# A change to a kernel

A Trainium2 kernel in raw Bass. Each change is traced through the code before it is run; then its result is given, and at the end why.

## The inputs

From the reference program:

~~~python
kernel_name = 'mk_decoder_postln_d4_seqx_r4_2c54ce'
~~~

The reference program's inputs, by name, type and shape:

~~~text
x: float32 [8, 256, 256]
ctx_1024: float32 [8, 120, 256]
fside_SxS2_0: float32 [256, 120]
mask_BxSxS2_ik1: int32 [8, 256, 120]
mask_BxS2_if0: int32 [8, 120]
L0_attn_Wq: float32 [256, 256]
L0_attn_bq: float32 [256]
L0_attn_Wk: float32 [256, 256]
L0_attn_bk: float32 [256]
L0_attn_Wv: float32 [256, 256]
L0_attn_bv: float32 [256]
L0_attn_Wo: float32 [256, 256]
L0_attn_bo: float32 [256]
L0_xattn_Wq: float32 [256, 256]
L0_xattn_bq: float32 [256]
L0_xattn_Wk: float32 [256, 256]
L0_xattn_bk: float32 [256]
L0_xattn_Wv: float32 [256, 256]
L0_xattn_bv: float32 [256]
L0_ffn_Wg: float32 [256, 8]
L0_ffn_W_in: float32 [8, 256, 1024]
L0_ffn_W_out: float32 [8, 512, 256]
L1_attn_w_lqkv: float32 [128, 384]
L1_attn_b_lqkv: float32 [384]
L1_attn_w_gqkv: float32 [128, 384]
L1_attn_b_gqkv: float32 [384]
L1_attn_w_comp: float32 [1024, 256]
L1_attn_b_comp: float32 [256]
L1_attn_w_lproj: float32 [128, 128]
L1_attn_b_lproj: float32 [128]
L1_attn_w_gproj: float32 [128, 128]
L1_attn_b_gproj: float32 [128]
L1_attn_w_gate: float32 [256, 2]
L1_attn_b_gate: float32 [2]
L1_xattn_WQ: float32 [16, 256, 16]
L1_xattn_WK: float32 [16, 256, 16]
L1_xattn_WV: float32 [16, 256, 16]
L1_xattn_WO: float32 [256, 256]
L1_ffn_weight: float32 [256, 256]
L1_ffn_bias: float32 [256]
L2_attn_proj_w: float32 [256, 768]
L2_attn_proj_b: float32 [768]
L2_attn_filter_time: float32 [2, 1, 512, 256]
L2_xattn_Wq: float32 [256, 256]
L2_xattn_bq: float32 [256]
L2_xattn_Wk: float32 [256, 256]
L2_xattn_bk: float32 [256]
L2_xattn_Wv: float32 [256, 256]
L2_xattn_bv: float32 [256]
L2_xattn_random_weights: float32 [256, 256]
L2_xattn_random_bias: float32 [256]
L2_ffn_router_W: float32 [256, 15]
L2_ffn_router_b: float32 [15]
L2_ffn_sW1: float32 [256, 256]
L2_ffn_sb1: float32 [256]
L2_ffn_sW2: float32 [256, 256]
L2_ffn_sb2: float32 [256]
L2_ffn_eW1: float32 [15, 256, 256]
L2_ffn_eb1: float32 [15, 256]
L2_ffn_eW2: float32 [15, 256, 256]
L2_ffn_eb2: float32 [15, 256]
L3_attn_Wq: float32 [256, 256]
L3_attn_bq: float32 [256]
L3_attn_Wk: float32 [256, 256]
L3_attn_bk: float32 [256]
L3_attn_Wv: float32 [256, 2048]
L3_attn_bv: float32 [2048]
L3_attn_gamma: float32 [256]
L3_attn_beta: float32 [256]
L3_xattn_Wq: float32 [256, 256]
L3_xattn_Wk: float32 [256, 256]
L3_xattn_Wv: float32 [256, 256]
L3_xattn_gq: float32 [16]
L3_xattn_bq: float32 [16]
L3_xattn_gk: float32 [16]
L3_xattn_bk: float32 [16]
L3_xattn_Wp: float32 [256, 256]
L3_xattn_bp: float32 [256]
L3_ffn_wqkv: float32 [2, 256, 1536]
L3_ffn_q_scale: float32 [2, 64]
L3_ffn_k_scale: float32 [2, 64]
L3_ffn_wo: float32 [2, 512, 256]
L3_ffn_ln_g: float32 [2, 256]
L3_ffn_ln_b: float32 [2, 256]
L3_ffn_w1: float32 [2, 256, 1364]
L3_ffn_b1: float32 [2, 1364]
L3_ffn_w2: float32 [2, 682, 256]
L3_ffn_b2: float32 [2, 256]
~~~

## The kernel

This version passes the check below. Parts that the changes do not touch are left out, as marked.

~~~python
from contextlib import ExitStack, contextmanager
import numpy as np
import concourse.bass as bass
from concourse import mybir
F32 = mybir.dt.float32
BF16 = mybir.dt.bfloat16
I32 = mybir.dt.int32
U32 = mybir.dt.uint32
ALU = mybir.AluOpType
ACT = mybir.ActivationFunctionType
AX = mybir.AxisListType
P = 128
B, L, D = 8, 256, 256
LC = 120
T = B * L
TILES = T // P
GROUP = 2 * L
GROUPS = T // GROUP
GT = GROUP // P
GC = 2 * LC
KT = D // P
# ... lines 22 to 26 left out
    S = Names()
    S.x_copied = sem("x_copied")
    S.qk_done = sem("qk_done")
    S.q_stored = sem("q_stored")
    S.k_stored = sem("k_stored")
    S.v_done = sem("v_done")
    S.v_stored = sem("v_stored")
    S.scores_done = sem("scores_done")
    S.max_done = sem("max_done")
    S.probs_done = sem("probs_done")
    S.probsT_done = sem("probsT_done")
    S.probsT_stored = sem("probsT_stored")
    S.out_done = sem("out_done")
    S.out_stored = sem("out_stored")
    S.oT_done = sem("oT_done")
    S.oT_stored = sem("oT_stored")
    S.y_done = sem("y_done")
    S.residual_done = sem("residual_done")
    S.var_done = sem("var_done")
    S.rstd_done = sem("rstd_done")
    S.norm_done = sem("norm_done")
    S.xT_done = sem("xT_done")
    S.vector_step = sem("vector_step")
    S.scalar_step = sem("scalar_step")
    S.pool_step = sem("pool_step")
    S.aux_done = sem("aux_done")
    S.aux_stored = sem("aux_stored")
    S.hid_done = sem("hid_done")
    S.hid_stored = sem("hid_stored")
    S.outT_stored = sem("outT_stored")
    S.out_turned = sem("out_turned")
    S.k_normed = sem("k_normed")
    S.x_normed = sem("x_normed")
    S.x_in_used = sem("x_in_used")
    S.x_tok_stored = sem("x_tok_stored")
    S.pair0_stored = sem("pair0_stored")
    S.pair1_stored = sem("pair1_stored")
    S.side_added = sem("side_added")
    S.xT_stored = sem("xT_stored")
    S.back0_stored = sem("back0_stored")
    S.back1_stored = sem("back1_stored")
    S.q_done = sem("q_done")
    S.k_done = sem("k_done")
    S.q_squared = sem("q_squared")
    S.k_squared = sem("k_squared")
    S.q_summed = sem("q_summed")
    S.k_summed = sem("k_summed")
    S.rq_done = sem("rq_done")
    S.rk_done = sem("rk_done")
    S.q_rotated = sem("q_rotated")
    S.k_straight = sem("k_straight")
    S.q_turned = sem("q_turned")
    S.k_turned = sem("k_turned")
    S.stats_done = sem("stats_done")
    S.mean_done = sem("mean_done")
    S.y_added = sem("y_added")
    S.gk_done = sem("gk_done")
    S.gk_stored = sem("gk_stored")
    S.gv_done = sem("gv_done")
    S.gv_stored = sem("gv_stored")
    S.cg_done = sem("cg_done")
    S.cg_stored = sem("cg_stored")
    S.sums_done = sem("sums_done")
    S.table_done = sem("table_done")
    S.slot_done = sem("slot_done")
    S.hot_done = sem("hot_done")
    S.share_done = sem("share_done")
    S.shareT_done = sem("shareT_done")
    S.shareT_stored = sem("shareT_stored")
    S.row_turned = sem("row_turned")
    S.row_stored = sem("row_stored")
    S.inner_done = sem("inner_done")
    S.inner_stored = sem("inner_stored")
    S.back_summed = sem("back_summed")
    S.blank_done = sem("blank_done")
    S.pre_stats = sem("pre_stats")
    S.pre_mean = sem("pre_mean")
    S.pre_var = sem("pre_var")
    S.pre_rstd = sem("pre_rstd")
    S.pre_normed = sem("pre_normed")
    S.mu_done = sem("mu_done")
    S.xc_stored = sem("xc_stored")
    S.sq_stored = sem("sq_stored")
    S.spread_done = sem("spread_done")
    S.root_done = sem("root_done")
    S.inverse_done = sem("inverse_done")
    S.xc_scaled = sem("xc_scaled")
    S.xn_stored = sem("xn_stored")
    S.gelu_done = sem("gelu_done")
    S.bias_added = sem("bias_added")
    S.k_rounded = sem("k_rounded")
    S.gate_stored = sem("gate_stored")
    S.zeros_done = sem("zeros_done")
    S.gate_done = sem("gate_done")
    return S, [S.x_copied, S.gate_done], 93
SPEC = {
    0: [("wq", 2, 256), ("wk", 2, 256), ("wv", 2, 256), ("wo", 2, 256), ("bq", 1, 2), ("bk", 1, 2),
        ("bv", 1, 256), ("bo", 1, 256)],
    1: [("wq", 2, 256), ("wk", 2, 256), ("wv", 2, 256), ("bq", 1, 2), ("bk", 1, 2), ("bv", 1, 256)],
    2: [("w_in", 16, 1024), ("w_out", 32, 256), ("wg", 2, 8)],
    3: [("lq", 1, 128), ("lk", 1, 128), ("lv", 1, 128), ("gq", 1, 128), ("gk", 1, 128), ("gv", 1, 128),
# ... lines 128 to 144 left out
HIGH = 24592
PLACE = {0: 0, 1: HIGH, 2: 0, 3: HIGH, 4: 0, 5: HIGH, 6: 0, 7: HIGH, 8: 0, 9: 17984, 10: 0, 11: 4096}
WEIGHT_WORDS = 28208
WORK_WORDS = 14544
def words(stage):
    return sum(tiles * cols for _, tiles, cols in SPEC[stage])
def weights_of(K, stage):
    at, out = PLACE[stage], {}
    assert at + words(stage) <= WEIGHT_WORDS, (stage, at + words(stage))
    for name, tiles, cols in SPEC[stage]:
        view = K.weights[:, at:at + tiles * cols].rearrange("p (k c) -> p k c", k=tiles)
# ... lines 156 to 160 left out
        self.K, self.at = K, 0
# ... lines 162 to 165 left out
        view = self.K.work[:, self.at:self.at + size]
# ... lines 167 to 177 left out
def turn(nc, K):
    with nc.Block(no_gpsimd_drain=True) as block:
        yield block
    new_turn(nc, K)
def start_weights(sp, K, stage):
    at = PLACE[stage]
    sp.dma_start(K.weights[:, at:at + words(stage)], K.packed[stage]).then_inc(K.weights_loaded, 16)
def weights_are_in(engine, K, stage):
    engine.wait_ge(K.weights_loaded, 16 * (K.stages.index(stage) + 1))
def follow_weights(sp, K, stage):
    weights_are_in(sp, K, stage)
    if K.stages.index(stage) + 1 < len(K.stages):
        start_weights(sp, K, K.stages[K.stages.index(stage) + 1])
def load_weights(nc, K, stage, first=lambda sp: None):
    with turn(nc, K) as block:
        @block.sync
        def _(sp):
            first(sp)
            follow_weights(sp, K, stage)
def mm(nc, out, pairs):
    for i, (lhsT, rhs) in enumerate(pairs):
        ins = nc.tensor.matmul(out, lhsT, rhs, start=(i == 0), stop=(i == len(pairs) - 1))
    return ins
class Chain:
    def __init__(self, engine, semaphore, done=0):
        self.engine, self.semaphore, self.done = engine, semaphore, done
# ... lines 204 to 209 left out
def copy_half(nc, copy, K, xs, g, k):
    copy(xs[:, k, :], K.x_feat[:, k, bass.ds(g * GROUP, GROUP)]).then_inc(K.S.x_copied, 1)
def tail_buffers(K, A, xn=None):
    t = Names()
    t.r = A(GT, D)
    t.xn = A(GT, D) if xn is None else xn
    t.stats = A(GT, 6)
    t.mv = A(GT, 2)
    t.rstd = A(GT)
    return t
def tail_vector(nc, v, K, t, g, y=None, residual=None, whole=None, before=0, round=0, bank=0):
    S = K.S
# ... lines 222 to 231 left out
def add_x(nc, v, K, t, g, y, p, round=0):
    v.wait_ge(K.S.y_done, GT * round + 2 * p + 2)
    nc.vector.tensor_tensor(t.r[:, 2 * p:2 * p + 2, :], y(p), K.x_tok[:, bass.ds(g * GT + 2 * p, 2), :], ALU.add
                            ).then_inc(K.S.residual_done, 2)
def pair_statistics(nc, v, K, t, p, before):
    S = K.S
# ... lines 238 to 245 left out
def normalise_tiles(nc, v, K, t, g, round=0, bank=0):
    S = K.S
# ... lines 248 to 256 left out
    late = Names()
    def vector(v):
        if make_r:
            make_r(v, g)
        for p in range(GT // 2):
            pair_statistics(nc, v, K, t, p, 0)
        normalise_tiles(nc, v, K, t, g, 0, bank)
# ... lines 264 to 266 left out
    late.vector, late.stored = vector, stored
    late.pool = lambda p: tail_pool(nc, p, K, t)
    late.tensor = lambda pe: tail_tensor(nc, pe, K, t, bank=bank)
    late.scalar = lambda a: tail_scalar(nc, a, K, t, g, bank=bank)
    late.sync = lambda sp: load(sp, g)
    late.used = lambda v: v.wait_ge(K.S.norm_done, TAIL_STEPS)
    return late
def run_late(nc, K, t, body, bank, make_r=None, load=lambda sp, g: None):
# ... lines 275 to 282 left out
        def _(sp):
            last.sync(sp)
        @block.gpsimd
        def _(p):
            last.pool(p)
        @block.tensor
        def _(pe):
            last.tensor(pe)
        @block.scalar
        def _(a):
            last.scalar(a)
        @block.vector
        def _(v):
            last.vector(v)
def tail_pool(nc, pool, K, t, round=0):
# ... lines 298 to 302 left out
def tail_tensor(nc, pe, K, t, before=0, bank=0):
# ... lines 304 to 306 left out
def turn_pair(nc, K, x, p, bank=0):
# ... lines 308 to 323 left out
LAG = 3
# ... lines 325 to 452 left out
def tail_buffers2(A):
    t = Names()
    t.stats, t.mv, t.rstd = A(2, 2, 6), A(2, 2, 2), A(2, 2)
    return t
# ... lines 457 to 468 left out
def batch_power(nc, p, K, t, b):
    n = b % 2
    p.wait_ge(K.S.var_done, b + 1)
    nc.gpsimd.tensor_tensor(t.rstd[:, n, :], t.rstd[:, n, :], K.minus_half[:, 0:2], ALU.pow).then_inc(K.S.rstd_done, 1)
def batch_normalise(nc, v, K, t, b):
    v.wait_ge(K.S.rstd_done, b + 1)
    for i in range(2):
        x = K.x_tok[:, 2 * b + i, :]
        ins = nc.vector.tensor_scalar(x, x, t.mv[:, b % 2, i, 0:1], t.rstd[:, b % 2, i:i + 1], ALU.subtract, ALU.mult)
    ins.then_inc(K.S.x_normed, 1)
def batch_turn(nc, pe, K, b, bank):
    pe.wait_ge(K.S.x_normed, b + 1)
    for k in range(KT):
        for i in range(2):
            ins = nc.tensor.transpose(K.bank[bank][:, (2 * k + i) * P:(2 * k + i + 1) * P],
                                      K.x_tok[:, 2 * b + i, k * P:(k + 1) * P], K.ident[:])
    ins.then_inc(K.S.xT_done, 1)
def batch_store(copy, eng, K, b, bank):
    eng.wait_ge(K.S.xT_done, b + 1)
    copy(K.x_feat[:, :, b * L:(b + 1) * L], K.bank[bank][:, :].rearrange("p (k t) -> p k t", k=KT)
         ).then_inc(K.S.xT_stored, 1)
def at_step(t, every, count):
    return t // every if t >= 0 and t % every == 0 and t // every < count else None
def heads_out(nc, K, A, weight, X, Z, least=None):
    S = K.S
    c = Names()
    H, HD, QUADS = 16, 16, 4
# ... lines 496 to 524 left out
    def turn_x(pe, b):
        batch_turn(nc, pe, K, b, Z)
# ... lines 527 to 556 left out
    def residual(v, b):
        x2 = K.x_tok[:, 2 * b:2 * b + 2, :]
        v.wait_ge(S.y_done, b + 1)
        nc.vector.tensor_tensor(x2, x2, K.bank[Z][:, :].rearrange("p (i d) -> p i d", i=2), ALU.add
                                ).then_inc(S.residual_done, 1)
        batch_statistics(nc, v, K, tail, b)
# ... lines 563 to 570 left out
def linear_attention(nc, K):
    W, S, A = weights_of(K, 0), K.S, Arena(K)
    H, HD = 16, 16
# ... lines 574 to 791 left out
    def residual(i):
        v.wait_ge(S.y_done, 2 * i + 2)
        v.wait_ge(S.gate_done, gates + i + 1)
        nc.vector.tensor_tensor(t.r[:, 2 * i:2 * i + 2, :], y(i).rearrange("p (i d) -> p i d", i=2),
                                t.r[:, 2 * i:2 * i + 2, :], ALU.add).then_inc(S.residual_done, 2)
# ... lines 797 to 806 left out
    def project(pe, w, b, keys):
        x, width = (K.ctx_feat[:, :, b * LC:(b + 1) * LC], LC) if keys else (K.x_feat[:, :, b * L:(b + 1) * L], L)
        for m in range(KT):
            ins = mm(nc, K.bank[c.KEYS if keys else c.Q][:, m * width:(m + 1) * width],
                     [(w[:, k, m * P:(m + 1) * P], x[:, k, :]) for k in range(KT)])
        ins.then_inc(S.k_done if keys else S.q_done, 1)
# ... lines 813 to 842 left out
    def turn_x(pe, b):
        if b:
            pe.wait_ge(S.xT_stored, b)
        batch_turn(nc, pe, K, b, c.X)
# ... lines 847 to 902 left out
        def _(sp):
            sp.dma_start(mask, K.mask.rearrange("(i p) k -> p i k", p=P)).then_inc(K.mask_loaded, 16)
            follow_weights(sp, K, 1)
# ... lines 906 to 1000 left out
def mixture_top2(nc, K):
    W, S, A = weights_of(K, 2), K.S, Arena(K)
    E, TOP, HT, ROW, SETS = 8, 2, 4, 258, 3
# ... lines 1004 to 1006 left out
    ALL = TOP * TILES * E
    PARTS = [(e, first, n) for e in range(E) for first, n in ((0, 3), (3, EACH - 3))]
    GROUPED, RING = len(PARTS), 4
# ... lines 1010 to 1298 left out
def local_global_attention(nc, K):
    W, S, A = weights_of(K, 3), K.S, Arena(K)
    H, HD = 8, 16
# ... lines 1302 to 1331 left out
        def _(sp):
            follow_weights(sp, K, 3)
# ... lines 1334 to 1359 left out
    with turn(nc, K) as block:
        @block.sync
        def _(sp):
            fill = K.rows_in.rearrange("(n p) c -> p n c", p=P)
            for k in range(KT):
                sp.dma_start(fill[:, :, k * P:(k + 1) * P], K.ident[:].unsqueeze(1).broadcast_to([P, 62, P])
                             ).then_inc(K.rows_cleared, 16)
            sp.dma_start(fill[:, :, D:D + 2], K.blank[:].unsqueeze(1).broadcast_to([P, 62, 2])
                         ).then_inc(K.rows_cleared, 16)
        @block.gpsimd
        def _(p):
            for b in range(B):
                batch_power(nc, p, K, tail, b)
        @block.tensor
        def _(pe):
# ... lines 1375 to 1440 left out
            def products(u):
# ... lines 1442 to 1450 left out
                for i in range(1 if b is None else 2):
                    for s, h in enumerate(heads(u)):
                        rows = slice(32 * (h % 4), 32 * (h % 4) + 32)
# ... lines 1454 to 1496 left out
            def turn_x(b):
                pe.wait_ge(S.cg_stored, min(b // 2 + 2, GROUPS))
                if b:
                    pe.wait_ge(S.xT_stored, b)
                batch_turn(nc, pe, K, b, YX)
# ... lines 1502 to 1529 left out
        def _(a):
# ... lines 1531 to 1584 left out
            def gates(g):
# ... lines 1586 to 1611 left out
        def _(v):
# ... lines 1613 to 1646 left out
            def normalise(n):
                tiles = 1 if batch_of_unit(2 * n) is None else 2
                e, half = divmod(n, 2)
# ... lines 1650 to 1693 left out
            def residual(b):
                for n in range(2):
                    for c in range(2):
                        x = K.x_tok[:, 2 * b + n, c * P:(c + 1) * P]
                        i = 2 * (b % 2) + n
                        ins = nc.vector.scalar_tensor_tensor(out=x, in0=both[:, b % 2, n, c * P:(c + 1) * P],
                                                             scalar=gate[:, i, c:c + 1], in1=x, op0=ALU.mult, op1=ALU.add)
                ins.then_inc(S.residual_done, 1)
# ... lines 1702 to 1729 left out
def side_attention(nc, K):
    W, S, A = weights_of(K, 4), K.S, Arena(K)
    H, HD = 16, 16
    QUADS, LEAD, RING = 4, 4, 4
    UNITS = B * QUADS
    BACK = LEAD + 5
# ... lines 1736 to 1741 left out
    with turn(nc, K) as block:
        @block.sync
        def _(sp):
            follow_weights(sp, K, 4)
        @block.gpsimd
        def _(p):
            def subtract(u):
                p.wait_ge(S.max_done, u + 1)
                rows = probs[:, u % RING, :, :, :, :].rearrange("p r i s k -> p (r i s) k")
# ... lines 1751 to 1761 left out
        def _(pe):
            def project(b, keys):
# ... lines 1764 to 1777 left out
            def scores(u):
# ... lines 1779 to 1784 left out
                for i in range(2):
                    for r in range(2):
                        rows = slice(32 * (2 * (n % 2) + r), 32 * (2 * (n % 2) + r) + 32)
# ... lines 1788 to 1835 left out
        def _(a):
# ... lines 1837 to 1842 left out
            def exps(u):
                a.wait_ge(S.hid_stored, u + 1)
                rows = probs[:, u % RING, :, :, :, :].rearrange("p r i s k -> p (r i s k)")
# ... lines 1846 to 1922 left out
def quantised_linear(nc, K):
# ... lines 1924 to 1932 left out
        def _(sp):
            follow_weights(sp, K, 5)
# ... lines 1935 to 1950 left out
        def _(p):
            p.wait_ge(S.max_done, 1)
            nc.gpsimd.partition_all_reduce(peaks, peak, P, bass.bass_isa.ReduceOp.max).then_inc(S.aux_done, 1)
    with nc.Fori(0, GROUPS) as g:
        with turn(nc, K) as block:
            @block.gpsimd
            def _(p):
                tail_pool(nc, p, K, t)
            @block.tensor
            def _(pe):
                pe.wait_ge(S.x_copied, 1)
                for i in range(GT):
                    mm(nc, K.bank[2 + i // 2][:, (i % 2) * D:(i % 2 + 1) * D],
                       [(x16[:, k, i * P:(i + 1) * P], w16[:, k, :]) for k in range(KT)]).then_inc(S.y_done, 1)
                tail_tensor(nc, pe, K, t)
            @block.scalar
            def _(a):
                tail_scalar(nc, a, K, t, g)
            @block.vector
            def _(v):
                then = Chain(v, S.vector_step)
                round_to_e4m3(nc, then, x16, K.x_feat[:, :, bass.ds(g * GROUP, GROUP)], scale[:, 0:1], tmp, power
                              ).then_inc(S.x_copied, 1)
                def residual():
                    for i in range(GT // 2):
                        v.wait_ge(S.y_done, 2 * i + 2)
                        then(nc.vector.scalar_tensor_tensor(
                            out=y16[:, 2 * i:2 * i + 2, :], in0=K.bank[2 + i][:, :].rearrange("p (i d) -> p i d", i=2),
                            scalar=out_scale, in1=W["bias"].broadcast_to([P, 2, D]), op0=ALU.mult, op1=ALU.add))
                        nc.vector.tensor_tensor(t.r[:, 2 * i:2 * i + 2, :], y16[:, 2 * i:2 * i + 2, :],
                                                K.x_tok[:, bass.ds(g * GT + 2 * i, 2), :], ALU.add
                                                ).then_inc(S.residual_done, 2)
                tail_vector(nc, v, K, t, g, whole=residual)
def dft_matrices():
    n, k = np.arange(L)[:, None], np.arange(L)[None, :]
    angle = np.pi * ((2 * k + 1) * n % (4 * L)) / (2 * L)
    forward = np.concatenate([np.cos(angle), -np.sin(angle)], axis=1)
# ... lines 1988 to 2095 stand in the diff
    W, S, A = weights_of(K, 7), K.S, Arena(K)
    quarter, biases = A(1), A(2, KT)
    turns, whole = A(2, KT, L + LC), A(2, KT, L + LC)
    turned, folded = A(2, KT, D), A(2, KT, D)
    scored = lambda b: K.bank[c.SCORES][:, 0:2 * LC].rearrange("p (i k) -> p i k", i=2)
    c = one_head(nc, K, A, W, scored)
    STEPS = B + 5
    queries, keys = slice(0, L), slice(L, L + LC)
    with turn(nc, K) as block:
        @block.sync
        def _(sp):
            follow_weights(sp, K, 7)
        @block.gpsimd
        def _(p):
            nc.gpsimd.memset(quarter, float(np.pi / 2)).then_inc(S.pool_step, 1)
            for t in range(STEPS):
                if (b := at_step(t - 2, 1, B)) is not None:
                    batch_power(nc, p, K, c.tail, b)
        @block.tensor
        def _(pe):
            weights_are_in(pe, K, 7)
            for n, w in enumerate((W["wq"], W["wk"])):
# ... lines 2118 to 2127 left out
            for n in range(2):
                pe.wait_ge(S.aux_stored, n + 1)
# ... lines 2130 to 2133 left out
            pe.wait_ge(S.hid_stored, 3)
            for t in range(STEPS):
                if (b := at_step(t, 1, B)) is not None:
                    if b:
                        pe.wait_ge(S.q_turned, 2 * b)
                    c.project(pe, folded[:, 1, :, :], b, True)
# ... lines 2140 to 2235 left out
def mixture_top3(nc, K):
    W, S, A = weights_of(K, 8), K.S, Arena(K)
    E, TOP, ROW = 15, 3, 258
    ALL = TOP * TILES * E
    TILED = (TOP * T - E) // P + E
    RING, ROWS, SETS, REGS = 4, 8, 6, 8
# ... lines 2242 to 2252 left out
    tail = tail_buffers2(A)
# ... lines 2254 to 2256 left out
    experts, edges, tiles = A(E), A(TILES), A(TILED)
# ... lines 2258 to 2262 left out
    used, first, ends, ones = A(E), A(E), A(E), A(E)
    place, slot = A(TOP, TILES), A(TOP, TILES, dt=U32)
    reach, owner, table = A(E, TILES), A(TILED), A(TILED, dt=I32)
# ... lines 2266 to 2270 left out
    half = 2 * TILES * E
    CHUNKS = 4
    assert words(9) % CHUNKS == 0
    with turn(nc, K) as block:
# ... lines 2275 to 2318 left out
        def _(p):
# ... lines 2320 to 2351 left out
            for j in range(TILED):
                r = j % RING
                p.wait_ge(S.out_stored, j + 1)
                to = xt[:, j % ROWS, D + 1:D + 2].bitcast(U32)
# ... lines 2356 to 2494 left out
        def _(v):
# ... lines 2496 to 2529 left out
            sides = ((slice(0, 2), half, 0), (slice(2, 3), ALL - half, 1))
# ... lines 2531 to 2566 left out
            for b in range(B):
                x2 = K.x_tok[:, 2 * b:2 * b + 2, :]
# ... lines 2569 to 2588 left out
            def add_back(b):
                x2 = K.x_tok[:, 2 * b:2 * b + 2, :]
# ... lines 2591 to 2600 left out
def grouped_attention(nc, K):
    W, S, A = weights_of(K, 9), K.S, Arena(K)
    H, HD = 8, 32
    PAIRS, LEAD = 4, 6
    UNITS, QUADS = B * PAIRS, B * PAIRS // 2
    BACK = LEAD + 12
    STEPS = PAIRS * (B - 1) + BACK + 3
    TB, X, Y = (4, 5), 6, 7
    qT, kT, xs = A(2, KT, L), A(2, KT, L), A(2, KT, L)
# ... lines 2610 to 2615 left out
    tail = tail_buffers2(A)
# ... lines 2617 to 2640 left out
        def _(p):
            for t in range(STEPS):
                if (b := at_step(t - BACK, PAIRS, B)) is not None:
                    batch_power(nc, p, K, tail, b)
                if (b := at_step(t, PAIRS, B)) is not None:
                    p.wait_ge(S.pre_var, b + 1)
                    nc.gpsimd.tensor_tensor(pre.rstd[:, b % 2, :], pre.rstd[:, b % 2, :], K.minus_half[:, 0:2], ALU.pow
                                            ).then_inc(S.pre_rstd, 1)
# ... lines 2649 to 2661 left out
            def project(kind, w, b):
                take(kind, b)
                for m in range(KT):
                    ins = mm(nc, K.bank[Y][:, m * L:(m + 1) * L],
                             [(w[:, k, m * P:(m + 1) * P], xs[:, b % 2, k, :]) for k in range(KT)])
                ins.then_inc(S.aux_done, 1)
# ... lines 2668 to 2878 left out
            def residual(b):
                x = K.x_tok[:, 2 * b:2 * b + 2, :]
                v.wait_ge(K.y_in[b % 2], 16 * (b // 2 + 1))
                nc.vector.tensor_tensor(x, x, y[:, b % 2, :, :], ALU.add).then_inc(S.residual_done, 1)
# ... lines 2883 to 2912 left out
def sigmoid_attention(nc, K):
    W, S, A = weights_of(K, 10), K.S, Arena(K)
    H, HD, PAD = 16, 16, 32
# ... lines 2916 to 2938 left out
        def _(sp):
            follow_weights(sp, K, 10)
# ... lines 2941 to 3155 left out
            def residual(b):
                x2 = K.x_tok[:, 2 * b:2 * b + 2, :]
                v.wait_ge(S.y_done, b + 1)
                v.wait_ge(S.y_added, b + 1)
                nc.vector.tensor_tensor(x2, x2, K.bank[Z][:, :].rearrange("p (i d) -> p i d", i=2), ALU.add
                                        ).then_inc(S.residual_done, 1)
# ... lines 3162 to 3207 left out
def local_attention(nc, K, W, layer):
    S, A = K.S, Arena(K)
    H, HD, PAIRS = 8, 64, 4
# ... lines 3211 to 3235 left out
        def _(p):
            nc.gpsimd.memset(seen, 0.0).then_inc(S.pool_step, 1)
            p.wait_ge(S.pool_step, 1)
            for at, sign in ((0, 1), (P, -1), (2 * P, 1)):
                nc.gpsimd.affine_select(out=seen[:, at:at + P], in_=seen[:, at:at + P], compare_op=ALU.is_ge,
                                        fill=MASKED, base=0, pattern=[[-sign, P]], channel_multiplier=sign)
# ... lines 3242 to 3258 left out
    with turn(nc, K) as block:
# ... lines 3260 to 3279 left out
        def _(pe):
# ... lines 3281 to 3329 left out
            def products(u):
# ... lines 3331 to 3337 left out
                for s in range(2):
                    half, cols = slice(HD * s, HD * s + HD), slice((2 * m + s) * HD, (2 * m + s + 1) * HD)
                    nc.tensor.matmul(K.bank[X][half, 0:L], vh[:, b % 3, 0, cols], probsT[:, u % 2, s, 0:L],
                                     start=True, stop=False)
                for s in range(2):
                    half, cols = slice(HD * s, HD * s + HD), slice((2 * m + s) * HD, (2 * m + s + 1) * HD)
# ... lines 3344 to 3375 left out
            def turn_x(b):
# ... lines 3377 to 3488 left out
        def _(v):
# ... lines 3490 to 3567 left out
            def residual(b):
                v.wait_ge(S.y_done, b + 1)
                if b == 0:
                    v.wait_ge(K.x_saved_stored, 16)
                x2 = K.x_tok[:, 2 * b:2 * b + 2, :]
                nc.vector.tensor_tensor(x2, K.bank[M][:, :].rearrange("p (i d) -> p i d", i=2), x2, ALU.add
                                        ).then_inc(S.residual_done, 1)
# ... lines 3575 to 3605 left out
def local_ffn(nc, K, W, layer, last):
    S, A = K.S, Arena(K)
    HT, LEAD, RING = 6, 6, 4
    CHUNKS, PART = B * HT, 64
# ... lines 3610 to 3617 left out
    tail = tail_buffers2(A)
    w1, w2 = W["w1"][:, 2 * layer:2 * layer + 2, :], W["w2"][:, HT * layer:HT * layer + HT, :]
    def x2(b):
# ... lines 3621 to 3623 left out
    with turn(nc, K) as block:
# ... lines 3625 to 3652 left out
        def _(pe):
            def mean(b):
# ... lines 3655 to 3658 left out
                for k in range(KT):
                    x, cols = columns(b, k)
# ... lines 3661 to 3755 left out
        def _(v):
            def centre(b):
# ... lines 3758 to 3761 left out
                for k in range(KT):
                    x, cols = columns(b, k)
# ... lines 3764 to 3783 left out
            def products(n):
# ... lines 3785 to 3788 left out
                rows = slice(0, P if f < HT - 1 else PART)
# ... lines 3790 to 3792 left out
            def residual(b):
                v.wait_ge(S.y_done, b + 1)
                if last:
                    v.wait_ge(S.x_in_used, b + 1)
                else:
                    v.wait_ge(S.bias_added, b + 1)
                nc.vector.tensor_tensor(x2(b), x2(b), K.bank[Y][:, :].rearrange("p (i d) -> p i d", i=2), ALU.add
                                        ).then_inc(S.residual_done, 1)
# ... lines 3801 to 3815 left out
def local_transformer(nc, K):
    W = weights_of(K, 11)
    def save_x(sp):
        sp.dma_start(K.x_saved.rearrange("(i p) d -> p i d", p=P), K.x_tok[:]).then_inc(K.x_saved_stored, 16)
    load_weights(nc, K, 11, first=save_x)
# ... lines 3821 to 3824 left out
def decoder(nc, K, x_tok, x_feat, ctx_feat, mask, out):
    with ExitStack() as ctx:
        def sbuf(name, shape, dt=F32):
            return ctx.enter_context(nc.sbuf_tensor(name, shape, dt))
        K.x_tok = sbuf("x_tok", [P, TILES, D])
        K.x_feat = sbuf("x_feat", [P, KT, T])
        K.ctx_feat = sbuf("ctx_feat", [P, KT, B * LC])
        K.weights = sbuf("weights", [P, WEIGHT_WORDS])
# ... lines 3833 to 3837 left out
        K.bank = [ctx.enter_context(nc.psum_tensor(f"bank{i}", [P, 512], F32)) for i in range(8)]
        K.S, (first, last), count = allocate_signals(lambda name: ctx.enter_context(nc.semaphore(name)))
        K.signal_range = range(first.num, last.num + 1)
        assert len(K.signal_range) == count
        K.weights_loaded = ctx.enter_context(nc.semaphore("weights_loaded"))
        x_feat_loaded = ctx.enter_context(nc.semaphore("x_feat_loaded"))
        K.inputs_loaded = ctx.enter_context(nc.semaphore("inputs_loaded"))
        K.mask_loaded = ctx.enter_context(nc.semaphore("mask_loaded"))
        K.x_saved_stored = ctx.enter_context(nc.semaphore("x_saved_stored"))
        K.result_stored = ctx.enter_context(nc.semaphore("result_stored"))
        K.out = out
        K.mask = mask
        K.rows = nc.dram_tensor("head_rows", (B, 8, L, 32), F32, kind="Internal").ap()
        K.x_saved = nc.dram_tensor("x_saved", (T, D), F32, kind="Internal").ap()
        K.slots_in = nc.dram_tensor("slots_in", (6400, D), F32, kind="Internal").ap()
        K.slots_out = nc.dram_tensor("slots_out", (5120, D), F32, kind="Internal").ap()
        K.back_loaded_top2 = [ctx.enter_context(nc.semaphore(f"back_loaded_top2_{r}")) for r in range(4)]
        K.sent_top2 = [ctx.enter_context(nc.semaphore(f"sent_top2_{r}")) for r in range(4)]
        K.slots_loaded = [ctx.enter_context(nc.semaphore(f"slots_loaded_{r}")) for r in range(3)]
        K.scattered_top2 = ctx.enter_context(nc.semaphore("scattered_top2"))
        K.back_cleared = ctx.enter_context(nc.semaphore("back_cleared"))
        K.x_in_loaded = [ctx.enter_context(nc.semaphore(f"x_in_loaded_{r}")) for r in range(2)]
        K.y_in = [ctx.enter_context(nc.semaphore(f"y_in_{r}")) for r in range(2)]
        K.heads_out = [ctx.enter_context(nc.semaphore(f"heads_out_{r}")) for r in range(2)]
# ... lines 3862 to 3867 stand in the diff
        K.row_loaded = [ctx.enter_context(nc.semaphore(f"row_loaded_{r}")) for r in range(8)]
        K.expert_loaded = [ctx.enter_context(nc.semaphore(f"expert_loaded_{r}")) for r in range(6)]
        K.sent = [ctx.enter_context(nc.semaphore(f"sent_{r}")) for r in range(4)]
        K.back_loaded = [ctx.enter_context(nc.semaphore(f"back_loaded_{r}")) for r in range(4)]
        S = K.S
        K.blank = sbuf("blank", [P, 2])
        with turn(nc, K) as block:
            @block.sync
            def _(sp):
                sp.dma_start(K.x_feat[:], x_feat.rearrange("(k p) t -> p k t", p=P)).then_inc(x_feat_loaded, 16)
                start_weights(sp, K, K.stages[0])
                sp.dma_start(K.x_tok[:], x_tok.rearrange("(i p) d -> p i d", p=P)).then_inc(K.inputs_loaded, 16)
                sp.dma_start(K.ctx_feat[:], ctx_feat.rearrange("(k p) t -> p k t", p=P)).then_inc(K.inputs_loaded, 16)
                sp.wait_ge(x_feat_loaded, 16)
# ... lines 3882 to 3902 left out
        with turn(nc, K) as block:
            @block.sync
            def _(sp):
                sp.wait_ge(K.result_stored, 16 * B)
def rows(a, tiles):
    return a.reshape(tiles, P, -1).transpose(1, 0, 2).reshape(P, -1)
def pad_heads(w, heads, hd):
    out = np.zeros(w.shape[:-1] + (heads, 32), w.dtype)
    out[..., :hd] = w.reshape(w.shape[:-1] + (heads, hd))
    return out.reshape(w.shape[:-1] + (heads * 32,))
# ... lines 3913 to 3956 left out
def pack_6(I):
    i = named(I, "L2_attn_")
    dft, idft = dft_matrices()
# ... lines 3960 to 3982 left out
def pack_11(I):
# ... lines 3984 to 3988 left out
    def cols(a):
# ... lines 3990 to 3994 left out
PACK = {0: pack_0, 1: pack_1, 2: pack_2, 3: pack_3, 4: pack_4, 5: pack_5, 6: pack_6, 7: pack_7, 8: pack_8, 9: pack_9,
        10: pack_10, 11: pack_11}
def kernel(**inputs):
    import concourse.bacc as bacc
    from concourse.bass_utils import run_bass_kernel_spmd as run
    I = {k: np.asarray(v) for k, v in inputs.items()}
# ... lines 4001 to 4008 left out
    for s in K.stages:
        given = PACK[s](I)
# ... lines 4011 to 4026 left out
~~~

## The check

Each version is built for the chip and then run in the instruction-level simulator with its race detector on. The run must end, and the outputs must be finite and agree with the reference within bounds. A version can fail by a data race, a semaphore race, a deadlock, NaN or inf, wrong values, a read of memory that it has not written, or a refusal by the build. The simulator fills memory that was never written with NaN and refuses most reads of bytes that still belong to an earlier tile.

## Change 1, to the kernel above

~~~diff
--- before.py
+++ after.py
@@ -1988,108 +1988,227 @@
     inverse = np.concatenate([np.cos(angle).T, -np.sin(angle).T], axis=0) / L
     return forward.astype(np.float32), inverse.astype(np.float32)
 def long_convolution(nc, K):
-    load_weights(nc, K, 6)
     W, S, A = weights_of(K, 6), K.S, Arena(K)
-    ORDER = 2
-    xs = A(KT, GROUP)
-    gates = A(ORDER + 1, 2, 2, D)
-    filt = A(ORDER, 4, D)
-    spec = A(4, 2, D)
-    part = A(4, 2, D)
-    t = tail_buffers(K, A)
+    ORDER, STEPS = 2, B + 4
+    GATES, HALVES, BACK, X = (0, 1, 2), (3, 4), (5, 6), 7
+    gates = A(2, ORDER + 1, 2 * D)
+    sides = A(2, 2, 2, D)
+    direct, crossed = A(2, 2, 2, D), A(2, 2, 2, D)
+    spec = A(ORDER, 2, 2, D)
+    folded = A(2, 2, D)
+    tail = tail_buffers2(A)
+    at = words(6)
+    def spare(*shape):
+        nonlocal at
+        n = int(np.prod(shape))
+        view = K.weights[:, at:at + n]
+        at += n
+        assert at <= HIGH
+        names = "abcd"[:len(shape)]
+        return view.rearrange(f"p ({' '.join(names)}) -> p {' '.join(names)}", **dict(zip(names[:-1], shape)))
+    table, taps = spare(2, 2, P), spare(ORDER, 2, D)
+    filt, filt_x = spare(ORDER, 2, 2, D), spare(ORDER, 2, 2, D)
+    flipped = spare(2, D)
+    first = {}
+    for name, tiles, cols in SPEC[6]:
+        first[name] = sum(n * c for _, n, c in SPEC[6][:len(first)])
     with turn(nc, K) as block:
+        @block.sync
+        def _(sp):
+            weights_are_in(sp, K, 6)
+            half = P // 2
+            for odd in range(2):
+                for k in range(KT):
+                    rows, to = K.packed[6][odd:P:2, :], slice(half * k, half * k + half)
+                    dft = rows[:, first["dft"] + 2 * D * k:first["dft"] + 2 * D * (k + 1)].rearrange(
+                        "p (a c) -> p a c", a=2)[:, :, 0:P]
+                    sp.dma_start(table[to, odd, :, :], dft).then_inc(K.tables_loaded, 16)
+                    given = rows[:, first["taps"]:first["taps"] + 4 * D].rearrange("p (s k d) -> p s k d", s=ORDER, k=KT)
+                    sp.dma_start(taps[to, :, odd, :], given[:, :, k, :]).then_inc(K.tables_loaded, 16)
+            follow_weights(sp, K, 6)
+        @block.gpsimd
+        def _(p):
+            def combine(q):
+                b, s = divmod(q, 2)
+                p.wait_ge(S.probs_done, q + 1)
+                if b:
+                    p.wait_ge(*((S.pool_step, b), (S.out_done, 2 * b))[s])
+                nc.gpsimd.tensor_tensor(spec[:, s, :, :, :], direct[:, q % 2, :, :, :], crossed[:, q % 2, :, :, :], ALU.add
+                                        ).then_inc(S.side_added, 1)
+            def fold(b):
+                p.wait_ge(S.side_added, 2 * b + 1)
+                if b:
+                    p.wait_ge(S.out_done, 2 * b - 1)
+                for which, op in ((0, ALU.add), (1, ALU.subtract)):
+                    ins = nc.gpsimd.tensor_tensor(folded[:, which, :, :], spec[:, 0, 0, :, :], spec[:, 0, 1, :, :], op)
+                ins.then_inc(S.pool_step, 1)
+            for t in range(STEPS):
+                if (b := at_step(t - 1, 1, B)) is not None:
+                    combine(2 * b + 1)
+                if (b := at_step(t, 1, B)) is not None:
+                    combine(2 * b)
+                if (b := at_step(t, 1, B)) is not None:
+                    fold(b)
+                if (b := at_step(t - 1, 1, B)) is not None:
+                    batch_power(nc, p, K, tail, b)
         @block.tensor
         def _(pe):
+            def project(b, e):
+                if b:
+                    pe.wait_ge(S.q_stored, 3 * (b - 1) + e + 1)
+                for i in range(2):
+                    tokens = slice(b * L + i, (b + 1) * L, 2) if e < ORDER else slice(b * L + i * P, b * L + (i + 1) * P)
+                    ins = mm(nc, K.bank[GATES[e]][:, i * D:(i + 1) * D],
+                             [(K.x_feat[:, k, tokens], W["proj"][:, k, e * D:(e + 1) * D]) for k in range(KT)])
+                ins.then_inc(S.qk_done, 1)
+            def filters(s):
+                for odd in range(2):
+                    for n in range(2):
+                        ins = mm(nc, K.bank[3 + 2 * s + odd][:, n * D:(n + 1) * D],
+                                 [(table[:, odd, n, :], taps[:, s, odd, :])])
+                ins.then_inc(S.aux_done, 1)
+            def forward(b, s):
+                q = 2 * b + s
+                if s:
+                    pe.wait_ge(S.gate_done, b + 1)
+                else:
+                    pe.wait_ge(S.q_stored, 3 * b + 1)
+                if q:
+                    pe.wait_ge(S.hid_stored, q)
+                else:
+                    pe.wait_ge(S.table_done, 1)
+                for odd in range(2):
+                    for n in range(2):
+                        ins = mm(nc, K.bank[HALVES[odd]][:, n * D:(n + 1) * D],
+                                 [(table[:, odd, n, :], gates[:, b % 2, 0, odd * D:(odd + 1) * D])])
+                ins.then_inc(S.scores_done, 1)
+            def backward_even_odd(b):
+                pe.wait_ge(S.pool_step, b + 1)
+                if b:
+                    pe.wait_ge(S.gate_done, b)
+                else:
+                    pe.wait_ge(S.table_done, 2)
+                for odd in range(2):
+                    ins = mm(nc, K.bank[BACK[0]][:, odd * D:(odd + 1) * D],
+                             [(W["idft"][:, 2 * n, odd:D:2], folded[:, odd, n, :]) for n in range(2)])
+                ins.then_inc(S.out_done, 1)
+            def backward(b):
+                pe.wait_ge(S.side_added, 2 * b + 2)
+                if b:
+                    pe.wait_ge(S.y_added, b)
+                else:
+                    pe.wait_ge(S.aux_stored, 1)
+                for m in range(2):
+                    to = slice(m * P, (m + 1) * P)
+                    ins = mm(nc, K.bank[BACK[1]][:, m * D:(m + 1) * D],
+                             [(W["idft"][:, 2 * n, to], spec[:, 1, 0, n, :]) for n in range(2)] +
+                             [(flipped[:, n, to], spec[:, 1, 1, n, :]) for n in range(2)])
+                ins.then_inc(S.out_done, 1)
+            def turn_x(b):
+                if b:
+                    pe.wait_ge(S.xT_stored, b)
+                batch_turn(nc, pe, K, b, X)
+            weights_are_in(pe, K, 6)
+            for e in range(ORDER + 1):
+                project(0, e)
+            pe.wait_ge(K.tables_loaded, 128)
             for s in range(ORDER):
-                for m in range(4):
-                    ins = mm(nc, K.bank[2 * s + m // 2][:, (m % 2) * D:(m % 2 + 1) * D],
-                             [(W["dft"][:, k, m * P:(m + 1) * P], W["taps"][:, 2 * s + k, :]) for k in range(2)])
-                ins.then_inc(S.aux_done, 1)
+                filters(s)
+            for t in range(STEPS):
+                if (b := at_step(t, 1, B)) is not None:
+                    forward(b, 0)
+                if (b := at_step(t + 1, 1, B)) is not None and b:
+                    project(b, 0)
+                    project(b, 1)
+                if (b := at_step(t + 1, 1, B)) is not None and b:
+                    project(b, 2)
+                if (b := at_step(t - 1, 1, B)) is not None:
+                    backward(b)
+                if (b := at_step(t, 1, B)) is not None:
+                    backward_even_odd(b)
+                if (b := at_step(t - 2, 1, B)) is not None:
+                    turn_x(b)
+                if (b := at_step(t, 1, B)) is not None:
+                    forward(b, 1)
+        @block.scalar
+        def _(a):
+            weights_are_in(a, K, 6)
+            for n in range(2):
+                nc.scalar.copy(flipped[:, n, 0:D:2], W["idft"][:, 2 * n, 0:D:2])
+                ins = nc.scalar.mul(flipped[:, n, 1:D:2], W["idft"][:, 2 * n, 1:D:2], -1.0)
+            ins.then_inc(S.aux_stored, 1)
+            for s in range(ORDER):
+                a.wait_ge(S.table_done, s + 1)
+                nc.scalar.mul(filt_x[:, s, :, 0, :], filt[:, s, :, 1, :], -1.0)
+                nc.scalar.copy(filt_x[:, s, :, 1, :], filt[:, s, :, 0, :]).then_inc(S.aux_stored, 1)
+            for b in range(B):
+                batch_store(nc.scalar.copy, a, K, b, X)
         @block.vector
         def _(v):
+            def add_sides(to, banks):
+                even, odd = (K.bank[n][:, :].rearrange("p (n d) -> p n d", n=2) for n in banks)
+                nc.vector.tensor_tensor(to[:, 0, :, :], even, odd, ALU.add)
+                return nc.vector.tensor_tensor(to[:, 1, :, :], even, odd, ALU.subtract)
+            def store_gates(b, e):
+                v.wait_ge(S.qk_done, 3 * b + e + 1)
+                if b >= 2:
+                    v.wait_ge((S.scores_done, S.gate_done, S.residual_done)[e], (2 * b - 2, b - 1, b - 1)[e])
+                nc.vector.tensor_tensor(gates[:, b % 2, e, :].rearrange("p (i d) -> p i d", i=2),
+                                        K.bank[GATES[e]][:, :].rearrange("p (i d) -> p i d", i=2),
+                                        W["bproj"][:, :, e * D:(e + 1) * D].broadcast_to([P, 2, D]), ALU.add
+                                        ).then_inc(S.q_stored, 1)
+            def filtered(b, s):
+                q = 2 * b + s
+                v.wait_ge(S.scores_done, q + 1)
+                if q >= 2:
+                    v.wait_ge(S.probs_done, q - 1)
+                x = sides[:, q % 2, :, :, :]
+                add_sides(x, HALVES).then_inc(S.hid_stored, 1)
+                v.wait_ge(S.hid_stored, q + 1)
+                if q < 2:
+                    v.wait_ge(S.aux_stored, q + 2)
+                if q >= 2:
+                    v.wait_ge(S.side_added, q - 1)
+                for n, to, by in ((0, direct, filt), (1, crossed, filt_x)):
+                    ins = nc.vector.tensor_tensor(to[:, q % 2, :, :, :], x[:, :, n:n + 1, :].broadcast_to([P, 2, 2, D]),
+                                                  by[:, s, :, :, :], ALU.mult)
+                ins.then_inc(S.probs_done, 1)
+            def gate(b):
+                v.wait_ge(S.out_done, 2 * b + 1)
+                v.wait_ge(S.q_stored, 3 * b + 2)
+                nc.vector.tensor_tensor(gates[:, b % 2, 0, :], K.bank[BACK[0]][:, :], gates[:, b % 2, 1, :], ALU.mult
+                                        ).then_inc(S.gate_done, 1)
+            def residual(b):
+                x2, y = K.x_tok[:, 2 * b:2 * b + 2, :], gates[:, b % 2, 2, :]
+                v.wait_ge(S.out_done, 2 * b + 2)
+                v.wait_ge(S.q_stored, 3 * b + 3)
+                nc.vector.tensor_tensor(y, K.bank[BACK[1]][:, :], y, ALU.mult).then_inc(S.y_added, 1)
+                v.wait_ge(S.y_added, b + 1)
+                nc.vector.tensor_tensor(x2, x2, y.rearrange("p (i d) -> p i d", i=2), ALU.add
+                                        ).then_inc(S.residual_done, 1)
+                batch_statistics(nc, v, K, tail, b)
+            weights_are_in(v, K, 6)
+            for e in range(ORDER + 1):
+                store_gates(0, e)
             for s in range(ORDER):
                 v.wait_ge(S.aux_done, s + 1)
-                for n in range(2):
-                    nc.vector.tensor_copy(filt[:, s, 2 * n:2 * n + 2, :],
-                                          K.bank[2 * s + n][:, :].rearrange("p (m d) -> p m d", m=2))
-    def body(g, late):
-        with turn(nc, K) as block:
-            @block.tensor
-            def _(pe):
-                pe.wait_ge(S.x_copied, KT)
-                for e in range(ORDER + 1):
-                    for j in range(2):
-                        for i in range(2):
-                            ins = mm(nc, K.bank[2 * e + j][:, i * D:(i + 1) * D],
-                                     [(xs[:, k, (2 * j + i) * P:(2 * j + i + 1) * P],
-                                       W["proj"][:, k, e * D:(e + 1) * D]) for k in range(KT)])
-                        ins.then_inc(S.qk_done, 1)
-                late.tensor(pe)
-                for s in range(ORDER):
-                    pe.wait_ge(S.q_stored, 2 * (ORDER + 1))
-                    if s:
-                        pe.wait_ge(S.gate_done, 2)
-                    for m in (0, 2, 1, 3):
-                        mm(nc, K.bank[m][:, :], [(W["dft"][:, k, m * P:(m + 1) * P],
-                                                  gates[:, 0, k, :, :].rearrange("p j d -> p (j d)"))
-                                                 for k in range(2)]).then_inc(S.scores_done, 1)
-                    for f in range(2):
-                        pe.wait_ge(S.pool_step, 4 * s + 2 * f + 2)
-                        for m in range(2):
-                            for n in (f, f + 2):
-                                ins = nc.tensor.matmul(K.bank[4 + m][:, :], W["idft"][:, n, m * P:(m + 1) * P],
-                                                       spec[:, n, :, :].rearrange("p j d -> p (j d)"),
-                                                       start=(n == 0), stop=(n == 3))
-                            if f:
-                                ins.then_inc(S.out_done, 1)
-            @block.gpsimd
-            def _(p):
-                late.pool(p)
-                for n in range(4):
-                    s, f = divmod(n, 2)
-                    if n >= 2:
-                        p.wait_ge(S.out_done, 2 * s)
-                    for which, op in ((0, ALU.subtract), (2, ALU.add)):
-                        p.wait_ge(S.probs_done, 4 * n + which + 2)
-                        nc.gpsimd.tensor_tensor(spec[:, f + which, :, :], part[:, which, :, :],
-                                                part[:, which + 1, :, :], op).then_inc(S.pool_step, 1)
-            @block.scalar
-            def _(a):
-                copy_half(nc, nc.scalar.copy, K, xs, g, 1)
-                late.scalar(a)
-            @block.vector
-            def _(v):
-                copy_half(nc, nc.vector.tensor_copy, K, xs, g, 0)
-                late.vector(v)
-                for e in range(ORDER + 1):
-                    for j in range(2):
-                        v.wait_ge(S.qk_done, 2 * e + j + 1)
-                        nc.vector.tensor_tensor(gates[:, e, :, j, :],
-                                                K.bank[2 * e + j][:, :].rearrange("p (i d) -> p i d", i=2),
-                                                W["bproj"][:, :, e * D:(e + 1) * D].broadcast_to([P, 2, D]), ALU.add
-                                                ).then_inc(S.q_stored, 1)
-                for s in range(ORDER):
-                    for f in range(2):
-                        n = 2 * s + f
-                        v.wait_ge(S.scores_done, 4 * s + 2 * f + 2)
-                        for which, (x, y) in enumerate(((f, f), (2 + f, 2 + f), (f, 2 + f), (2 + f, f))):
-                            if n:
-                                v.wait_ge(S.pool_step, 2 * n - 1 + which // 2)
-                            ins = nc.vector.tensor_tensor(
-                                part[:, which, :, :], K.bank[x][:, :].rearrange("p (j d) -> p j d", j=2),
-                                filt[:, s, y:y + 1, :].broadcast_to([P, 2, D]), ALU.mult)
-                            ins.then_inc(S.probs_done, 1)
-                    for m in range(2):
-                        v.wait_ge(S.out_done, 2 * s + m + 1)
-                        ins = nc.vector.tensor_tensor(gates[:, 0, m, :, :].rearrange("p j d -> p (j d)"),
-                                                      K.bank[4 + m][:, :],
-                                                      gates[:, s + 1, m, :, :].rearrange("p j d -> p (j d)"), ALU.mult)
-                        ins.then_inc(S.gate_done if s == 0 else S.y_done, 1 if s == 0 else 2)
-                v.wait_ge(S.y_done, 4)
-                late.used(v)
-                for p in range(GT // 2):
-                    add_x(nc, v, K, t, g, lambda j: gates[:, 0, :, j, :], p)
-    run_late(nc, K, t, body, bank=6)
+                add_sides(filt[:, s, :, :, :], (3 + 2 * s, 4 + 2 * s)).then_inc(S.table_done, 1)
+            for t in range(STEPS):
+                if (b := at_step(t - 1, 1, B)) is not None:
+                    filtered(b, 1)
+                if (b := at_step(t, 1, B)) is not None:
+                    filtered(b, 0)
+                if (b := at_step(t + 1, 1, B)) is not None and b:
+                    store_gates(b, 0)
+                    store_gates(b, 1)
+                if (b := at_step(t + 1, 1, B)) is not None and b:
+                    store_gates(b, 2)
+                if (b := at_step(t, 1, B)) is not None:
+                    gate(b)
+                if (b := at_step(t - 1, 1, B)) is not None:
+                    residual(b)
+                if (b := at_step(t - 2, 1, B)) is not None:
+                    batch_normalise(nc, v, K, tail, b)
 TWO_PI = 2 * np.pi
 ROUND = 1.5 * 2 ** 23
 def random_feature_attention(nc, K):
@@ -3862,6 +3981,7 @@
         K.rows_in = nc.dram_tensor("rows_in", (62 * P, 258), F32, kind="Internal").ap()
         K.rows_back = nc.dram_tensor("rows_back", (3 * T, D), F32, kind="Internal").ap()
         K.weights_part = ctx.enter_context(nc.semaphore("weights_part"))
+        K.tables_loaded = ctx.enter_context(nc.semaphore("tables_loaded"))
         K.rows_cleared = ctx.enter_context(nc.semaphore("rows_cleared"))
         K.bias_copied = ctx.enter_context(nc.semaphore("bias_copied"))
         K.scattered_in = ctx.enter_context(nc.semaphore("scattered_in"))
~~~

### Trace

1. The hunks in order.
   - `long_convolution`: `load_weights` and the `Fori`-style `body`/`run_late` go. One `turn` over `STEPS = B + 4 = 12` replaces them.
   - Arena: `gates`, `sides`, `direct`, `crossed`, `spec`, `folded`, `tail`. Spare words of `K.weights`: `table`, `taps`, `filt`, `filt_x`, `flipped`.
   - sync: eight DMAs into `table` and `taps` on `tables_loaded`, then `follow_weights`.
   - gpsimd: `combine`, `fold`, `batch_power` (`side_added`, `pool_step`).
   - tensor: banks 0-2 gates, 3-4 halves, 5-6 back, 7 turn. Semaphores `qk_done`, `aux_done`, `scores_done`, `out_done`.
   - scalar: `flipped`, `filt_x` (`aux_stored`), `batch_store`.
   - vector: `add_sides`, `store_gates`, `filtered`, `gate`, `residual`, `batch_normalise`.
   - `decoder`: the new semaphore `tables_loaded`.

2. Space. Arena words: 3072 + 2048 + 4096 + 2048 + 1024 + 36 = 12324, under 14544. Spare words: 512 + 1024 + 2048 + 2048 + 512 = 6144 after `words(6)`, and `assert at <= HIGH` guards the end. Stage 7's weights land from 24592 on, so the load begun by `follow_weights` does not touch the spare region. `SPEC[6]` is left out, so `words(6)` itself cannot be formed.

3. Table DMAs. Row `odd + 2j` of tile `k` goes to partition `64k + j`, so partition m holds token 2m + odd. Each `dft` piece is [64, 2, 128], matching `table[to, odd, :, :]`; each tap piece is [64, 2, 256], matching `taps[to, :, odd, :]`. Eight DMAs of 16 make 128. `pe.wait_ge(K.tables_loaded, 128)` asks for the full total, so partial increments from overlapping DMAs cannot meet it early. Closed.

4. The mathematics. For frequency 255-k the angle is pi minus that of k, so even minus odd gives the conjugate of the upper half. `direct` is xr·(fr, fi) and `crossed` is xi·(-fi, fr); their sum is the complex product. `flipped` negates odd tokens, as the conjugate half needs. `folded` add/subtract serves even/odd outputs, and gates 0 and 1 are projected with step 2 to match. Gate 2 uses natural order, as does `backward`. Values agree in form.

5. Operands of `add_sides`. `nc.vector.tensor_tensor(to[:, 0, :, :], even, odd, ALU.add)` takes both inputs from `K.bank`. The Trainium skill's PSUM page says a VectorE instruction may take at most one tensor input from PSUM; given two, the chip reads the second as zeros and reports no error. That is a real fault on the chip. Whether the builder refuses it or the simulator models it is not shown. It stays open as possible wrong values or a refusal.

6. Start of the pipeline. Vector runs `store_gates(0, 0..2)`: `q_stored` = 3. The filters raise `aux_done` to 2 and vector raises `table_done` to 2. Scalar raises `aux_stored` to 1, 2 and 3 in turn; `filtered(0,0)` needs 2 and `filtered(0,1)` needs 3. Banks 3-4 are reused only after `table_done` 1, banks 5 and 6 only after `table_done` 2 or through `aux_stored`. Is bank 6 covered by `aux_stored >= 1` alone? `backward(0)` also waits `side_added` 2, which needs `filtered(0,1)`, later on vector than `add_sides` for s = 1. Closed.

7. Trip t=0.
   - tensor: `forward(0,0)` gives `scores_done` 1; `project(1,0..2)` waits `q_stored` 1, 2, 3 and gives `qk_done` 6; `backward_even_odd(0)` waits `pool_step` 1; `forward(0,1)` waits `gate_done` 1.
   - vector: `filtered(0,0)` gives `probs_done` 1; `store_gates(1, 0..2)` has b < 2, so no reuse wait, `q_stored` = 6; `gate(0)` waits `out_done` 1 and gives `gate_done` 1.
   - gpsimd: `combine(0)` on `probs_done` 1 gives `side_added` 1; `fold(0)` gives `pool_step` 1.
   
   All waits are met, and `forward(0,1)` ends with `scores_done` 2.

8. Trip t=1 on vector, in program order: `filtered(0,1)`, `filtered(1,0)`, `store_gates(2,0)`, `store_gates(2,1)`, `store_gates(2,2)`, `gate(1)`, `residual(0)`.
   - `filtered(0,1)`: `scores_done` 2, `aux_stored` 3. Met.
   - `filtered(1,0)`: q = 2, `scores_done` 3 from `forward(1,0)`, which needs `q_stored` 4 and `hid_stored` 2; `side_added` 1. Met.
   - `store_gates(2,0)`: `qk_done` 7, `scores_done` 2. Met.
   - `store_gates(2,1)`: `qk_done` 8, `gate_done` 1. Met by `gate(0)`.
   - `store_gates(2,2)`: `qk_done` 9, then `residual_done` >= b - 1 = 1.

9. Who raises `residual_done` before that? The only increment in this turn's printed code is the end of `residual(b)`: `).then_inc(S.residual_done, 1)`. `residual(0)` runs on vector at t=1 under `at_step(t - 1, 1, B)`, textually after `store_gates(b, 2)` of the same trip. At t=0 `at_step(-1, 1, B)` is None, so no residual has run. Could the value be left over? `turn` calls `new_turn` between blocks. Its body is left out, but every stage counts these semaphores from zero: `batch_normalise` waits `b + 1`, and the old body waited `x_copied` at `KT` in each turn. So the value is 0.

10. Could another engine raise it? The printed gpsimd, tensor and scalar bodies increment `pool_step`, `side_added`, `qk_done`, `scores_done`, `out_done`, `aux_done`, `aux_stored`, and through helpers `rstd_done`, `xT_done`, `xT_stored`. None touches `residual_done`. Vector therefore waits for an increment further down its own queue. The wait guards a true reuse, since `gates[:, 0, 2, :]` still holds batch 0's gate for `residual(0)`. The e = 1 slot has no such trouble, because `gate(0)` ran one trip earlier.

11. The others then stop too. Tensor finishes `backward(0)` (`out_done` 2) and `backward_even_odd(1)` (`out_done` 3), then `forward(1,1)` needs `gate_done` 2, which `gate(1)` never gives. gpsimd at t=1 reaches `batch_power` for batch 0 and waits on `var_done`. Scalar waits `xT_done` 1. Nothing can release vector.

12. Remaining places. `combine` reuse waits (`pool_step` b, `out_done` 2b), `fold` (`out_done` 2b - 1), `sides` (`probs_done` q - 1) and `direct`/`crossed` (`side_added` q - 1) each match the consumer's count. No race is found there.

13. Ranking. The self-wait at `store_gates(2,2)` is certain on every schedule and comes before any output is compared, so wrong values from step 5 could not be seen first. Only a build refusal of the two PSUM inputs would come earlier, and nothing printed shows one. The forecast is a deadlock on vector at t=1, with `residual_done` at 0 where 1 is wanted.

Verdict before the run: it deadlocks (chance of passing: 3 in 100).

### Result

The version was refused by the build.

~~~text
AssertionError: tensor_tensor: in0 and in1 cannot both be in PSUM; an instruction reads at most one non-scalar input from PSUM (copy one to SBUF first)
  line 4022, in decoder: SUBLAYERS[s](nc, K)
  line 2146, in long_convolution: @block.vector
  line 2195, in _: add_sides(filt[:, s, :, :, :], (3 + 2 * s, 4 + 2 * s)).then_inc(S.table_done, 1)
  line 2150, in add_sides: nc.vector.tensor_tensor(to[:, 0, :, :], even, odd, ALU.add)
~~~

## Trying a fix

Step 5 found it: the refused `tensor_tensor` at line 2150 has `even` and `odd` in PSUM, called from line 2195; its subtract has the same slip. SBUF must hold `odd`, with ordered reuse. Steps 8 and 9 found the `residual_done` self-wait, cured by storing gate 2 after `residual`.

~~~diff
--- before.py
+++ after.py
@@ -2146,8 +2146,11 @@
         @block.vector
         def _(v):
-            def add_sides(to, banks):
+            def add_sides(to, banks, n):
                 even, odd = (K.bank[n][:, :].rearrange("p (n d) -> p n d", n=2) for n in banks)
-                nc.vector.tensor_tensor(to[:, 0, :, :], even, odd, ALU.add)
-                return nc.vector.tensor_tensor(to[:, 1, :, :], even, odd, ALU.subtract)
+                nc.vector.tensor_copy(to[:, 1, :, :], odd).then_inc(S.x_copied, 1)
+                v.wait_ge(S.x_copied, 2 * n + 1)
+                nc.vector.tensor_tensor(to[:, 0, :, :], even, to[:, 1, :, :], ALU.add).then_inc(S.x_copied, 1)
+                v.wait_ge(S.x_copied, 2 * n + 2)
+                return nc.vector.tensor_tensor(to[:, 1, :, :], even, to[:, 1, :, :], ALU.subtract)
             def store_gates(b, e):
                 v.wait_ge(S.qk_done, 3 * b + e + 1)
@@ -2164,5 +2167,5 @@
                     v.wait_ge(S.probs_done, q - 1)
                 x = sides[:, q % 2, :, :, :]
-                add_sides(x, HALVES).then_inc(S.hid_stored, 1)
+                add_sides(x, HALVES, ORDER + q).then_inc(S.hid_stored, 1)
                 v.wait_ge(S.hid_stored, q + 1)
                 if q < 2:
@@ -2193,5 +2196,5 @@
             for s in range(ORDER):
                 v.wait_ge(S.aux_done, s + 1)
-                add_sides(filt[:, s, :, :, :], (3 + 2 * s, 4 + 2 * s)).then_inc(S.table_done, 1)
+                add_sides(filt[:, s, :, :, :], (3 + 2 * s, 4 + 2 * s), s).then_inc(S.table_done, 1)
             for t in range(STEPS):
                 if (b := at_step(t - 1, 1, B)) is not None:
@@ -2202,10 +2205,10 @@
                     store_gates(b, 0)
                     store_gates(b, 1)
-                if (b := at_step(t + 1, 1, B)) is not None and b:
-                    store_gates(b, 2)
                 if (b := at_step(t, 1, B)) is not None:
                     gate(b)
                 if (b := at_step(t - 1, 1, B)) is not None:
                     residual(b)
+                if (b := at_step(t + 1, 1, B)) is not None and b:
+                    store_gates(b, 2)
                 if (b := at_step(t - 2, 1, B)) is not None:
                     batch_normalise(nc, v, K, tail, b)
~~~

Every `add_sides` instruction now has at most one PSUM input, and the copied half is waited for before each use. `x_copied` climbs by two per call, 36 in all, and likely has no other user in this turn. At t=1 `residual(0)` precedes `store_gates(2, 2)`, while tensor needs that store only a trip later. No space is added. Left-out helpers, table layouts or the numerical bound could still hide a fault. Chance of passing: 80 in 100.

The patched version passed the check.

The pass confirms that the build accepts `add_sides` with one PSUM input and that the run ends without a reported race; the patched version was not run on a chip. The patch cures the fault. It gives up reading `odd` directly: VectorE makes a copy first, and add and subtract run in sequence. No run tested the move of `store_gates(b, 2)` or the second wait alone. That `x_copied` is free here was a guess at left-out helpers.

## Why change 1 failed

A VectorE instruction may take at most one tensor input from PSUM; the PSUM page of the Trainium skill states this, and the build asserts it as the instruction is emitted. Before the change, the filters left their banks by `tensor_copy`, and each product took one bank with `filt` or `gates` from SBUF.

By the code, a second rule was broken too: an engine must not wait for an increment that stands later in its own queue.

On a chip. The build refuses this version, so no program exists and nothing reaches a chip.

The trace in hindsight. Step 5 quoted the deciding line and rule, then left it open: "Whether the builder refuses it or the simulator models it is not shown." Step 13 ranked it below the self-wait because "nothing printed shows one". A broken operand rule that this build enforces belongs first: the build checks instructions before any semaphore is run, and the check counts a refusal by the build as a failure. The two `K.bank` reads and the skill's rule were enough to rank a build refusal ahead of the deadlock.

The self-wait of steps 8 to 11 stands by the code, though no run showed it. The patched version no longer has it, since `store_gates(b, 2)` now follows `residual(b)` in the trip. The arena sum of step 2 recounts correctly, and the patch adds no words to it.

To carry over. When a VectorE operation combines two matmul results directly, trace both tensor inputs to their memory; two PSUM inputs break an operand rule that this build enforces. Rank such a break ahead of any deadlock or wrong value that needs the program to run.
